# A change to a kernel

A Trainium2 kernel in raw Bass. Each change is traced through the code before it is run; then its result is given, and at the end why.

## The inputs

From the reference program:

~~~python
kernel_name = 'mk_macaron_d2_jaxref_r8_c3f962'
~~~

The reference program's inputs, by name, type and shape:

~~~text
L0_attn_x: float32 [16, 256, 128]
L0_attn_norm1_w: float32 [128]
L0_attn_Wx: float32 [128, 128]
L0_attn_Wy: float32 [128, 128]
L0_attn_conv_w: float32 [4, 128]
L0_attn_conv_b: float32 [128]
L0_attn_Wi: float32 [128, 128]
L0_attn_Wa: float32 [128, 128]
L0_attn_lam: float32 [128]
L0_attn_Wo: float32 [128, 128]
L0_attn_norm2_w: float32 [128]
L0_attn_Wg: float32 [128, 512]
L0_attn_Wu: float32 [128, 512]
L0_attn_Wd: float32 [512, 128]
L0_ffn_weight_q: int8 [128, 128]
L0_ffn_weight_scale: float32 [128]
L0_ffn_bias: float32 [128]
L1_attn_Wq: float32 [128, 128]
L1_attn_bq: float32 [128]
L1_attn_Wk: float32 [128, 128]
L1_attn_bk: float32 [128]
L1_attn_Wv: float32 [128, 128]
L1_attn_bv: float32 [128]
L1_attn_Wg: float32 [128, 128]
L1_attn_bg: float32 [128]
L1_attn_Wo: float32 [128, 128]
L1_attn_bo: float32 [128]
L1_ffn_Wg_s: float32 [256, 128]
L1_ffn_Wu_s: float32 [256, 128]
L1_ffn_Wd_s: float32 [128, 256]
L1_ffn_Wg: float32 [8, 256, 128]
L1_ffn_Wu: float32 [8, 256, 128]
L1_ffn_Wd: float32 [8, 128, 256]
L1_ffn_Wr: float32 [8, 128]
L1_ffn_rb: float32 [8]
~~~

## The kernel

This version passes the check below. Parts that the changes do not touch are left out, as marked.

~~~python
from contextlib import ExitStack
import concourse.bass as bass
from concourse import mybir
ALU = mybir.AluOpType
ACT = mybir.ActivationFunctionType
AX = mybir.AxisListType
# ... lines 7 to 12 stand in the diff
GROUP = 512
TILES = GROUP // P
GROUPS = TOKENS // GROUP
PAIRS = GROUPS // 2
SEQS = GROUP // S
HID = 512
HJ = HID // P
TAPS = 4
# ... lines 21 to 26 stand in the diff
C_CONST = 8.0
N1W, CW0, CB, LAM, N2W, BQ, BK, BG = 0, 1, 5, 6, 7, 8, 9, 10
# ... lines 29 to 44 stand in the diff
        rows = sb("rows", [P, NROWS])
        w_sq = sb("w_sq", [P, 5, P])
        w_gu = sb("w_gu", [P, 2, HID])
        w_dn = sb("w_dn", [P, HJ, P])
        a_sq = sb("a_sq", [P, 5, P])
# ... lines 50 to 59 stand in the diff
        wx_n = sb("wx_n", [P, 2, P])
        wgu_n = sb("wgu_n", [P, 2, HID])
# ... lines 62 to 65 left out
        def two(name, shape, dt=F32):
            return [sb(f"{name}{h}", shape, dt) for h in range(2)]
# ... lines 68 to 75 left out
        xn = two("xn", [P, TILES, P])
        xt = two("xt", [P, GROUP])
# ... lines 78 to 84 left out
        tt = two("tt", [P, TILES, P])
# ... lines 86 to 91 left out
        bufE = two("bufE", [P, GROUP])
        h1 = two("h1", [P, TILES, P])
# ... lines 94 to 99 stand in the diff
        tseg2 = two("tseg2", [P, GROUP // 2])
        probs = two("probs", [P, TILES, E_ROUTED])
# ... lines 102 to 109 stand in the diff
        s_load = sem("s_load")
        s_load2 = sem("s_load2")
        s_act_sp = sem("s_act_sp")
        s_const = sem("s_const")
        s_pool_const = sem("s_pool_const")
        s_act_const = sem("s_act_const")
        s_stats = sem("s_stats")
        s_mom = sem("s_mom"); s_mean = sem("s_mean")
        s_mv = sem("s_mv")
# ... lines 119 to 121 left out
        s_x = sem("s_x")
        s_xtr = sem("s_xtr")
        s_xt = sem("s_xt")
# ... lines 125 to 127 left out
        s_xb = sem("s_xb"); s_xp = sem("s_xp"); s_r2a = sem("s_r2a"); s_r2b = sem("s_r2b"); s_r2 = sem("s_r2")
        s_t = sem("s_t"); s_ttr = sem("s_ttr"); s_tx = sem("s_tx")
        s_conv = sem("s_conv"); s_y = sem("s_y"); s_gates = sem("s_gates"); s_sig = sem("s_sig")
        s_a = sem("s_a"); s_a2 = sem("s_a2"); s_om = sem("s_om"); s_sq = sem("s_sq"); s_ix = sem("s_ix")
        s_b = sem("s_b"); s_scan = sem("s_scan"); s_yb = sem("s_yb"); s_hy = sem("s_hy")
        s_mix = sem("s_mix"); s_h1 = sem("s_h1"); s_ss = sem("s_ss"); s_s2a = sem("s_s2a"); s_s2 = sem("s_s2")
        s_u = sem("s_u"); s_utr = sem("s_utr"); s_ut = sem("s_ut"); s_fg = sem("s_fg"); s_fu = sem("s_fu")
        s_gelu = sem("s_gelu"); s_hid = sem("s_hid"); s_ffn = sem("s_ffn"); s_xh = sem("s_xh")
        s_qkg = sem("s_qkg"); s_v = sem("s_v"); s_qk = sem("s_qk"); s_vb = sem("s_vb")
# ... lines 137 to 149 stand in the diff
            return buf[:, :].rearrange("p (b s) -> p b s", b=SEQS)
        def n(i, h, ph=0):
            return 2 * i + (h + 1 + GROUPS * ph)
# ... lines 153 to 156 left out
        def transposes(pe, ps, src, idn):
            for t in range(TILES):
                m = pe.transpose(ps[:, t * P:(t + 1) * P], src[:, t, :], idn)
# ... lines 160 to 167 stand in the diff
            for h in range(2):
                dve.wait_ge(s_stats, n(i, h, ph))
                dve.tensor_tensor(msum[h][:, :], stats[h][:, :, 1], stats[h][:, :, 4], ALU.add)
                dve.tensor_tensor(mdif[h][:, :], stats[h][:, :, 1], stats[h][:, :, 4], ALU.subtract)
                dve.tensor_tensor(m2[h][:, :], stats[h][:, :, 2], stats[h][:, :, 5], ALU.add).then_inc(s_mom, 1)
            for h in range(2):
                dve.wait_ge(s_mom, n(i, h, ph))
# ... lines 175 to 187 left out
        def ln_gpsimd(pool, i, ph):
            for h in range(2):
                pool.wait_ge(s_mv, n(i, h, ph))
                pool.tensor_tensor(ve[h][:, :], var[h][:, :], ln_eps[:, :], ALU.add).then_inc(s_ve, 1)
                pool.wait_ge(s_ve, n(i, h, ph))
                pool.tensor_tensor(rstd[h][:, :], ve[h][:, :], neg_half[:, :], ALU.pow).then_inc(s_rstd, 1)
# ... lines 194 to 224 stand in the diff
                dve.wait_ge(s_xn, n(i, h, ph))
                dve.tensor_reduce(amax[h][:, :], xn[h][:, :, :], AX.X, ALU.max,
                                  apply_absolute_value=True).then_inc(s_amax, 1)
            for h in range(2):
                dve.wait_ge(s_amax, n(i, h, p))
                dve.tensor_scalar(qs[h][:, :], amax[h][:, :], Q_EPS, 1.0 / 127.0, ALU.max, ALU.mult).then_inc(s_qs, 1)
# ... lines 231 to 325 left out
        def l0_gpsimd(pool, i, ph):
# ... lines 327 to 344 left out
            for h in range(2):
                pool.wait_ge(s_ss, n(i, h))
                pool.tensor_tensor(ss[h][:, :], ss[h][:, :], rms_eps[:, :], ALU.add).then_inc(s_s2a, 1)
                pool.wait_ge(s_s2a, n(i, h))
                pool.tensor_tensor(r2[h][:, :], ss[h][:, :], neg_half[:, :], ALU.pow).then_inc(s_s2, 1)
            for h in range(2):
                pool.wait_ge(s_h1, n(i, h))
                pool.tensor_tensor(xg(i, h), xg(i, h), h1[h][:, :, :], ALU.add).then_inc(s_xh, 1)
# ... lines 353 to 359 stand in the diff
            for h in range(2):
                pe.matmul(pb(h, 2)[:, :], wx_n[:, 1, :], xt[h][:, :], start=True, stop=True).then_inc(s_y, 1)
            for h in range(2):
                pe.wait_ge(s_conv, i * (2 * PAD) + (2 * (PAD - 1) + h + 1))
                pe.matmul(pb(h, 3)[:, :], w_sq[:, 3, :], xc[h][:, :, :], start=True, stop=True)
                pe.matmul(pb(h, 0)[:, :], w_sq[:, 2, :], xc[h][:, :, :], start=True, stop=True).then_inc(s_gates, 1)
            for h in range(2):
                pe.wait_ge(s_hy, n(i, h))
# ... lines 368 to 374 stand in the diff
                    if j >= 2:
                        pe.wait_ge(s_gelu, i * (2 * HJ) + (2 * (j - 2) + h + 1))
# ... lines 377 to 423 left out
        def route_vector(dve, i, p, ph):
# ... lines 425 to 436 left out
            for h in range(2):
                dve.wait_ge(s_cmp, n(i, h, p))
                dve.tensor_tensor(eq[h][:, :, :, :], eq[h][:, :, :, :],
                                  lower[:, None, :, :].to_broadcast([P, TILES, E_ROUTED, E_ROUTED]),
                                  ALU.mult).then_inc(s_cml, 1)
            for h in range(2):
                dve.wait_ge(s_cml, n(i, h, p))
                dve.tensor_tensor(gt[h][:, :, :, :], gt[h][:, :, :, :], eq[h][:, :, :, :], ALU.add).then_inc(s_cms, 1)
            for h in range(2):
                dve.wait_ge(s_cms, n(i, h, p))
# ... lines 447 to 534 stand in the diff
        def gla_vector(dve, i, ph):
            ln_vector(dve, i, ph)
            for h in range(2):
                dve.wait_ge(s_v, n(i, h))
                dve.tensor_tensor(hid[h][:, 0, :].rearrange("p (t d) -> p t d", t=TILES),
                                  pb(h, 0)[:, :].rearrange("p (t d) -> p t d", t=TILES),
                                  rows[:, None, R_BV:R_BV + P].to_broadcast([P, TILES, P]), ALU.add).then_inc(s_vb, 1)
# ... lines 542 to 580 left out
        def gla_gpsimd(pool, i, ph):
            ln_gpsimd(pool, i, ph)
            for h in range(2):
                pool.wait_ge(s_xn, n(i, h, ph))
                pool.tensor_tensor(xg(i, h), xg(i, h), rows[:, None, R_BO:R_BO + P].to_broadcast([P, TILES, P]),
                                   ALU.add).then_inc(s_xbo, 1)
# ... lines 587 to 632 left out
        def gla_scalar(act, i):
            xt_scalar(act, i, 1)
            for h in range(2):
# ... lines 636 to 638 left out
                act.activation(tseg[h][:, :], pb(h, 3)[:, :], ACT.Sigmoid, bias=cols[:, BG:BG + 1]).then_inc(s_qk, 1)
            for h in range(2):
                act.wait_ge(s_cross, n(i, h))
                act.activation(across[h][:, :, :], pb(h, 0)[:, 0:SEQS * P].rearrange("p (b c) -> p b c", b=SEQS),
                               ACT.Copy).then_inc(s_cc, 1)
# ... lines 644 to 659 stand in the diff
            dve.tensor_scalar(wx_n[:, :, :], w_sq[:, 0:2, :], cols[:, N1W:N1W + 1], None, ALU.mult)
            dve.tensor_scalar(wgu_n[:, :, :], w_gu[:, :, :], cols[:, N2W:N2W + 1], None, ALU.mult).then_inc(s_const, 1)
            dve.wait_ge(s_act_const, 1)
            dve.tensor_scalar(sp[:, 3:4], cols[:, LAM:LAM + 1], 0.0, sp[:, 2:3], ALU.max, ALU.add).then_inc(s_const, 1)
            dve.wait_ge(s_const, 2)
# ... lines 665 to 687 stand in the diff
            pool.wait_ge(s_pool_const, 1)
            pool.wait_ge(s_const, 1)
            with pool.Fori(0, PAIRS) as i:
                quant_gpsimd(pool, i, 0, 0)
            with pool.Fori(0, PAIRS) as i:
                l0_gpsimd(pool, i, 1)
            with pool.Fori(0, PAIRS) as i:
# ... lines 695 to 704 stand in the diff
            with pe.Fori(0, PAIRS) as i:
                quant_tensor(pe, i, 0)
            with pe.Fori(0, PAIRS) as i:
                l0_tensor(pe, i)
            with pe.Fori(0, PAIRS) as i:
                quant_tensor(pe, i, 1)
# ... lines 711 to 731 stand in the diff
            act.activation(sp[:, 1:2], sp[:, 0:1], ACT.Exp, scale=-1.0).then_inc(s_act_sp, 1)
            act.wait_ge(s_act_sp, 2)
            act.activation(sp[:, 2:3], sp[:, 1:2], ACT.Ln, bias=1.0).then_inc(s_act_const, 1)
            act.wait_ge(s_const, 3)
            with act.Fori(0, PAIRS) as i:
                quant_scalar(act, i, 0)
            with act.Fori(0, PAIRS) as i:
                l0_scalar(act, i)
            with act.Fori(0, PAIRS) as i:
# ... lines 741 to 754 stand in the diff
    from concourse.bass_utils import run_bass_kernel_spmd as run
    v = {k: np.asarray(a) for k, a in inputs.items()}
    c = np.ascontiguousarray
    def across(*vectors):
# ... lines 759 to 767 stand in the diff
        w = 1 << lv
        col = np.arange(64)[None, :] // w
# ... lines 770 to 776 stand in the diff
        "cols_in": np.stack([v["L0_attn_norm1_w"], *v["L0_attn_conv_w"], v["L0_attn_conv_b"], v["L0_attn_lam"],
                             v["L0_attn_norm2_w"], v["L1_attn_bq"], v["L1_attn_bk"], v["L1_attn_bg"]], axis=1),
# ... lines 779 to 781 left out
        "l0_dn": v["L0_attn_Wd"].reshape(HJ, P, D).transpose(1, 0, 2),
        "l1_sq": np.stack([v["L1_attn_" + k] for k in ("Wq", "Wk", "Wv", "Wg", "Wo")], axis=1),
# ... lines 784 to 798 stand in the diff
    got = r.results[0]["out"]
    return c(got.reshape(P, PAIRS, 2, TILES, D).transpose(1, 2, 3, 0, 4).reshape(B, S, D))
~~~

## The check

Each version is built for the chip and then run in the instruction-level simulator with its race detector on. The run must end, and the outputs must be finite and agree with the reference within bounds. A version can fail by a data race, a semaphore race, a deadlock, NaN or inf, wrong values, a read of memory that it has not written, or a refusal by the build. The simulator fills memory that was never written with NaN and refuses most reads of bytes that still belong to an earlier tile. The race detector takes semaphore waits and drains, with what follows from them, as order. Queue order serves between TensorE's matmuls and transposes, except in the row-tile case below; on another engine it does not order a compute instruction's write after an earlier compute instruction's read, whatever the distance. It also counts as data races, when nothing orders them, two engines on one PSUM bank and 32-partition quadrant, reads included; two matmuls from different row tiles of one tiling mode into one bank and quadrant; and two Pool instructions in which different Q7 cores both read or both write the same 16 partitions, the cores being counted from each operand's start partition. A wait on an engine's compute instruction covers its earlier compute instructions. Most reads of SBUF or PSUM bytes last written under another tensor's name are refused, padding included.

## Change 1, to the kernel above

~~~diff
--- before.py
+++ after.py
@@ -7,6 +7,7 @@
 F32 = mybir.dt.float32
 BF16 = mybir.dt.bfloat16
 I32 = mybir.dt.int32
+U8 = mybir.dt.uint8
 P = 128
 B, S, D = 16, 256, 128
 TOKENS = B * S
@@ -21,6 +22,12 @@
 PAD = TAPS - 1
 E_ROUTED, E_ALL, INNER = 8, 9, 256
 IJ = INNER // P
+SHARED = E_ROUTED
+TOP_K = 2
+NT = TOP_K * TOKENS // P + E_ROUTED
+REGION = TOKENS + P
+BLK = 4
+NB = NT // BLK
 LEVELS = 7
 LN_EPS, RMS_EPS, Q_EPS = 1e-5, 1e-6, 1e-6
 MAGIC = 1.5 * 2.0 ** 23
@@ -29,16 +36,42 @@
 NCOLS = 11
 R_WS, R_QB, R_BV, R_BO, R_RB = 0, P, 2 * P, 3 * P, 4 * P
 NROWS = 4 * P + E_ROUTED
+K_ID, K_BEFORE, K_LOWER, K_REGION, K_PAD, K_J, K_J128 = 0, P, 2 * P, 2 * P + 64, 2 * P + 72, 2 * P + 80, 2 * P + 80 + NT
+NCONST = 2 * P + 80 + 2 * NT
 def macaron_kernel(nc, x_in, wq64, cols_in, rows_in, l0_sq, l0_gu, l0_dn, l1_sq, moe_gu, moe_dn, moe_r,
-                   ident_in, masks_in, lower_in, out):
+                   consts_in, masks_in, rows_by_expert, rows_done, out):
     with ExitStack() as ctx:
         def sb(name, shape, dt=F32):
             return ctx.enter_context(nc.sbuf_tensor(name, shape, dt))
         def sem(name):
             return ctx.enter_context(nc.semaphore(name))
+        ctx.enter_context(nc.allow_low_precision(reason="whole numbers below 2^24"))
         x = sb("x", [P, PAIRS, 2, GROUP])
-        xt_all = sb("xt_all", [P, PAIRS, 2, GROUP])
-        cw = sb("cw", [P, PAIRS, 2, TILES * E_ALL])
+        first2 = sb("first2", [P, PAIRS, 2, TOP_K * TILES * E_ROUTED])
+        place = sb("place", [P, PAIRS, 2, TILES * E_ROUTED])
+        score = sb("score", [P, PAIRS, 2, TOP_K * TILES])
+        gidx = sb("gidx", [P, PAIRS, 2, TOP_K * TILES], I32)
+        carry = [sb(f"carry{h}", [P, E_ROUTED]) for h in range(2)]
+        cnt = sb("cnt", [P, E_ROUTED])
+        tl = sb("tl", [P, 4, E_ROUTED])
+        tiles_e = sb("tiles_e", [P, E_ROUTED])
+        cum = sb("cum", [P, E_ROUTED])
+        start_row = sb("start_row", [P, E_ROUTED])
+        padidx = sb("padidx", [P, E_ROUTED], I32)
+        cmp = sb("cmp", [P, NT, E_ROUTED])
+        cmpt = sb("cmpt", [P, NT, E_ROUTED])
+        etabf = sb("etabf", [P, NT])
+        stab = sb("stab", [P, NT])
+        rtabf = sb("rtabf", [P, NT])
+        etab = sb("etab", [P, NB, BLK], I32)
+        rtab = sb("rtab", [P, NB, BLK], I32)
+        comp = sb("comp", [P, PAIRS * 2, TILES * E_ROUTED])
+        comp2 = sb("comp2", [P, PAIRS * 2, TOP_K, TILES * E_ROUTED])
+        zeros = sb("zeros", [P, P])
+        ones8 = sb("ones8", [P, E_ROUTED])
+        half8 = sb("half8", [P, TOP_K * TILES])
+        ones_bf = sb("ones_bf", [P, P], BF16)
+        before_bf = sb("before_bf", [P, P], BF16)
         wq_int = sb("wq_int", [P, P, 2], I32)
         wq = sb("wq", [P, P], BF16)
         cols = sb("cols", [P, NCOLS])
@@ -50,10 +83,12 @@
         e_gu = sb("e_gu", [P, E_ALL, 2, INNER])
         e_dn = sb("e_dn", [P, E_ALL, IJ, P])
         w_r = sb("w_r", [P, E_ROUTED])
-        ident = sb("ident", [P, P])
+        consts = sb("consts", [P, NCONST])
+        ident = consts[:, K_ID:K_ID + P]
         ident_bf = sb("ident_bf", [P, P], BF16)
-        masks = sb("masks", [P, (LEVELS - 1) * 256 + GROUP], I32)
-        lower = sb("lower", [P, E_ROUTED, E_ROUTED])
+        masks = sb("masks", [P, (LEVELS - 1) * 256 + GROUP], U8)
+        lower = consts[:, K_LOWER:K_LOWER + 64].rearrange("p (e j) -> p e j", e=E_ROUTED)
+        region = consts[:, K_REGION:K_REGION + E_ROUTED]
         neg_half = sb("neg_half", [P, TILES])
         ln_eps = sb("ln_eps", [P, TILES])
         rms_eps = sb("rms_eps", [P, TILES])
@@ -94,6 +129,7 @@
         ss = two("ss", [P, TILES])
         gate = two("gate", [P, HJ, GROUP])
         hid = two("hid", [P, HJ, GROUP])
+        masks_wide = hid[0][:, :, :].rearrange("p j c -> p (j c)").bitcast(I32)
         at = two("at", [P, GROUP])
         across = two("across", [P, SEQS, P])
         tseg = two("tseg", [P, GROUP])
@@ -102,8 +138,20 @@
         gt = two("gt", [P, TILES, E_ROUTED, E_ROUTED])
         eq = two("eq", [P, TILES, E_ROUTED, E_ROUTED])
         rank = two("rank", [P, TILES, E_ROUTED])
-        sg = two("sg", [P, GROUP])
-        eh = [[sb(f"eh{a}{j}", [P, GROUP]) for j in range(IJ)] for a in range(2)]
+        chosen = two("chosen", [P, TILES, E_ROUTED], BF16)
+        slot = two("slot", [P, TILES, E_ROUTED])
+        slotf = two("slotf", [P, TOP_K, TILES, E_ROUTED])
+        scoref = two("scoref", [P, TOP_K, TILES, E_ROUTED])
+        sidx = two("sidx", [P, TOP_K * TILES], I32)
+        gi = two("gi", [P, TOP_K * TILES], I32)
+        sc = two("sc", [P, TOP_K * TILES])
+        got = two("got", [P, TOP_K * TILES, P])
+        tin = [sb(f"tin{k}", [P, P]) for k in range(BLK)]
+        tout = [sb(f"tout{k}", [P, P]) for k in range(BLK)]
+        tint = two("tint", [P, P])
+        tsil = two("tsil", [P, INNER])
+        thid = two("thid", [P, INNER])
+        thidt = two("thidt", [P, IJ, P])
         bank = [ctx.enter_context(nc.psum_tensor(f"bank{i}", [P, GROUP], F32)) for i in range(8)]
         def pb(h, k):
             return bank[4 * h + k]
@@ -137,13 +185,26 @@
         s_q0 = sem("s_q0"); s_lvl = sem("s_lvl"); s_upd = sem("s_upd")
         s_pred = sem("s_pred"); s_cross = sem("s_cross"); s_cc = sem("s_cc"); s_o = sem("s_o")
         s_oc = sem("s_oc"); s_op = sem("s_op"); s_xbo = sem("s_xbo"); s_dg = sem("s_dg")
-        s_xta = sem("s_xta"); s_rl = sem("s_rl"); s_rlb = sem("s_rlb"); s_pr = sem("s_pr"); s_cmp = sem("s_cmp")
-        s_cml = sem("s_cml"); s_cms = sem("s_cms"); s_rank = sem("s_rank"); s_rk2 = sem("s_rk2")
-        s_cw = sem("s_cw")
-        s_eg = sem("s_eg"); s_eu = sem("s_eu")
-        s_silu = sem("s_silu"); s_eh = sem("s_eh"); s_ed = sem("s_ed"); s_acc = sem("s_acc")
+        s_rl = sem("s_rl"); s_rlb = sem("s_rlb"); s_pr = sem("s_pr"); s_cmp = sem("s_cmp")
+        s_cml = sem("s_cml"); s_cms = sem("s_cms"); s_rank = sem("s_rank"); s_first2 = sem("s_first2")
+        s_pref = sem("s_pref"); s_slot = sem("s_slot"); s_prod = sem("s_prod"); s_idx = sem("s_idx")
+        s_place = sem("s_place")
+        s_scat = [sem(f"s_scat{h}") for h in range(2)]
+        s_tab = sem("s_tab")
+        s_zero = sem("s_zero"); s_zfill = sem("s_zfill"); s_pad = sem("s_pad")
+        s_sg = sem("s_sg"); s_su = sem("s_su"); s_silu = sem("s_silu"); s_sh = sem("s_sh"); s_sd = sem("s_sd")
+        s_xsh = sem("s_xsh")
+        s_gi = sem("s_gi"); s_sc = sem("s_sc"); s_add0 = sem("s_add0"); s_add1 = sem("s_add1")
+        s_got = [sem(f"s_got{h}") for h in range(2)]
+        s_in = [sem(f"s_in{k}") for k in range(BLK)]
+        s_st = [sem(f"s_st{k}") for k in range(BLK)]
+        s_tt = sem("s_tt"); s_ttc = sem("s_ttc"); s_tgu = sem("s_tgu"); s_tsil = sem("s_tsil")
+        s_thid = sem("s_thid"); s_tht = sem("s_tht"); s_thc = sem("s_thc"); s_tdn = sem("s_tdn")
+        s_tyc = sem("s_tyc")
         s_out = sem("s_out")
-        LOADS = 14
+        LOADS = 13
+        rows_done_flat = rows_done
+        rows_done = rows_done.rearrange("(b k p) d -> p b k d", b=NB, k=BLK)
         def xg(i, h):
             return x[:, i, h, :].rearrange("p (t d) -> p t d", t=TILES)
         def seqs(buf):
@@ -160,8 +221,6 @@
             return m
         def ln_vector(dve, i, ph):
             for h in range(2):
-                if ph:
-                    dve.wait_ge(s_x, n(i, h, ph - 1))
                 for t in range(TILES):
                     m = dve.bn_stats(stats[h][:, t, :], xg(i, h)[:, t, :])
                 m.then_inc(s_stats, 1)
@@ -194,31 +253,12 @@
         def xt_tensor(pe, i, ph, k):
             for h in range(2):
                 pe.wait_ge(s_xn, n(i, h, ph))
-                transposes(pe, pb(h, 0), xn[h], ident[:, :]).then_inc(s_xtr, 1)
+                transposes(pe, pb(h, 0), xn[h], ident).then_inc(s_xtr, 1)
         def xt_scalar(act, i, k):
             for h in range(2):
                 act.wait_ge(s_xtr, n(i, h, k))
                 act.activation(xt[h][:, :], pb(h, 0)[:, :], ACT.Copy).then_inc(s_xt, 1)
         block = ctx.enter_context(nc.Block())
-        @block.sync
-        def _(sp_):
-            for g in range(PAIRS):
-                sp_.dma_start(x[:, g, :, :], x_in[:, g, :, :]).then_inc(s_load, 16)
-            for dst, src in ((cols, cols_in), (rows, rows_in), (ident, ident_in),
-                             (masks, masks_in)):
-                sp_.dma_start(dst[:, :], src).then_inc(s_load, 16)
-            sp_.dma_start(wq_int[:, :, :], wq64.bitcast(I32).rearrange("p (n w) -> p n w", w=2)).then_inc(s_load, 16)
-            sp_.dma_start(lower[:, :, :], lower_in).then_inc(s_load, 16)
-            sp_.dma_start(w_sq[:, :, :], l0_sq).then_inc(s_load, 16)
-            sp_.dma_start(w_gu[:, :, :], l0_gu).then_inc(s_load, 16)
-            sp_.dma_start(w_dn[:, :, :], l0_dn).then_inc(s_load, 16)
-            sp_.dma_start(w_r[:, :], moe_r).then_inc(s_load, 16)
-            sp_.dma_start(a_sq[:, :, :], l1_sq).then_inc(s_load2, 16)
-            sp_.dma_start(e_gu[:, :, :, :], moe_gu).then_inc(s_load2, 16)
-            sp_.dma_start(e_dn[:, :, :, :], moe_dn).then_inc(s_load2, 16)
-            sp_.wait_ge(s_x, GROUPS * 6)
-            sp_.dma_start(out, x[:, :, :, :]).then_inc(s_out, 16)
-            sp_.wait_ge(s_out, 16)
         def quant_vector(dve, i, p, ph):
             ln_vector(dve, i, ph)
             for h in range(2):
@@ -353,7 +393,7 @@
         def l0_tensor(pe, i):
             for h in range(2):
                 pe.wait_ge(s_t, n(i, h))
-                transposes(pe, pb(h, 0), tt[h], ident[:, :]).then_inc(s_ttr, 1)
+                transposes(pe, pb(h, 0), tt[h], ident).then_inc(s_ttr, 1)
             for h in range(2):
                 pe.wait_ge(s_tx, n(i, h))
                 pe.matmul(pb(h, 1)[:, :], wx_n[:, 0, :], xt[h][:, :], start=True, stop=True).then_inc(s_xb, 1)
@@ -368,7 +408,7 @@
                 tile_mm(pe, pb(h, 1), bufE[h], w_sq[:, 4, :]).then_inc(s_mix, 1)
             for h in range(2):
                 pe.wait_ge(s_u, n(i, h))
-                transposes(pe, pb(h, 3), tt[h], ident[:, :]).then_inc(s_utr, 1)
+                transposes(pe, pb(h, 3), tt[h], ident).then_inc(s_utr, 1)
             for j in range(HJ):
                 for h in range(2):
                     pe.wait_ge(s_ut, n(i, h))
@@ -447,88 +487,272 @@
                 dve.tensor_reduce(rank[h][:, :, :], gt[h][:, :, :, :], AX.X, ALU.add).then_inc(s_rank, 1)
             for h in range(2):
                 dve.wait_ge(s_rank, n(i, h, p))
-                dve.tensor_scalar(rank[h][:, :, :], rank[h][:, :, :], 2.0, 0.5, ALU.is_lt, ALU.mult).then_inc(s_rk2, 1)
-            for h in range(2):
-                dve.wait_ge(s_rk2, n(i, h, p))
-                cwg = cw[:, i, h, :].rearrange("p (t e) -> p t e", t=TILES)
-                dve.tensor_tensor(cwg[:, :, 1:], rank[h][:, :, :], probs[h][:, :, :], ALU.mult).then_inc(s_cw, 1)
+                f2 = first2[:, i, h, :].rearrange("p (r t e) -> p r t e", r=TOP_K, t=TILES)
+                for r in range(TOP_K):
+                    dve.tensor_scalar(f2[:, r, :, :], rank[h][:, :, :], float(r), None, ALU.is_equal)
+                dve.tensor_scalar(chosen[h][:, :, :], rank[h][:, :, :], float(TOP_K), None, ALU.is_lt).then_inc(s_first2, 1)
+            for h in range(2):
+                dve.wait_ge(s_pref, n(i, h, p))
+                dve.wait_ge(s_slot, 2 * i + (h + 1 + (GROUPS + 1) * p))
+                pref = pb(h, 1)[:, 0:(TILES + 1) * E_ROUTED].rearrange("p (t e) -> p t e", e=E_ROUTED)
+                dve.tensor_tensor(slot[h][:, :, :], pref[:, 0:TILES, :],
+                                  carry[h][:, None, :].to_broadcast([P, TILES, E_ROUTED]), ALU.add)
+                dve.tensor_tensor(carry[1 - h][:, :], carry[h][:, :], pref[:, TILES, :], ALU.add).then_inc(s_slot, 1)
+            for h in range(2):
+                dve.wait_ge(s_slot, 2 * i + (h + 2 + (GROUPS + 1) * p))
+                f2 = first2[:, i, h, :].rearrange("p (r t e) -> p r t e", r=TOP_K, t=TILES)
+                bc = [P, TOP_K, TILES, E_ROUTED]
+                dve.tensor_tensor(slotf[h][:, :, :, :], f2, slot[h][:, None, :, :].to_broadcast(bc), ALU.mult)
+                dve.tensor_tensor(scoref[h][:, :, :, :], f2, probs[h][:, None, :, :].to_broadcast(bc),
+                                  ALU.mult).then_inc(s_prod, 1)
+            for h in range(2):
+                dve.wait_ge(s_prod, n(i, h, p))
+                dve.tensor_reduce(sidx[h][:, :], slotf[h][:, :, :, :].rearrange("p r t e -> p (r t) e"), AX.X, ALU.add)
+                dve.tensor_reduce(score[:, i, h, :], scoref[h][:, :, :, :].rearrange("p r t e -> p (r t) e"),
+                                  AX.X, ALU.add).then_inc(s_idx, 1)
+            for j in range(IJ):
+                for h in range(2):
+                    dve.wait_ge(s_silu, 2 * IJ * i + (2 * j + h + 1 + GROUPS * IJ * p))
+                    dve.wait_ge(s_su, 2 * IJ * i + (2 * j + h + 1 + GROUPS * IJ * p))
+                    dve.tensor_tensor(hid[h][:, j, :], gate[h][:, j, :], pb(h, 3)[:, :], ALU.mult).then_inc(s_sh, 1)
+            for h in range(2):
+                dve.wait_ge(s_sd, n(i, h, p))
+                dve.scalar_tensor_tensor(out=x[:, i, h, :], in0=pb(h, 0)[:, :], scalar=0.5, in1=x[:, i, h, :],
+                                         op0=ALU.mult, op1=ALU.add).then_inc(s_xsh, 1)
+            for h in range(2):
+                dve.wait_ge(s_scat[h], 16 * TOP_K * TILES * (i + (1 + PAIRS * p)))
         def route_gpsimd(pool, i, p, ph):
             ln_gpsimd(pool, i, ph)
             for h in range(2):
-                pool.wait_ge(s_xt, n(i, h, [0, 2][p]))
-                pool.tensor_copy(xt_all[:, i, h, :], xt[h][:, :]).then_inc(s_xta, 1)
+                pool.wait_ge(s_idx, n(i, h, p))
+                pool.tensor_tensor(place[:, i, h, :].rearrange("p (t e) -> p t e", t=TILES), slot[h][:, :, :],
+                                   region[:, None, :].to_broadcast([P, TILES, E_ROUTED]), ALU.subtract).then_inc(s_place, 1)
+                for r in range(TOP_K):
+                    for t in range(TILES):
+                        k = r * TILES + t
+                        pool.indirect_dma_start(out=rows_by_expert, out_offset=bass.IndirectOffsetOnAxis(
+                            ap=sidx[h][:, k:k + 1], axis=0), in_=xn[h][:, t, :], in_offset=None).then_inc(s_scat[h], 16)
         def route_tensor(pe, i, p, ph):
             xt_tensor(pe, i, ph, [0, 2][p])
             for h in range(2):
                 pe.wait_ge(s_xt, n(i, h, [0, 2][p]))
                 tile_mm(pe, pb(h, 1), xt[h], w_r[:, :], E_ROUTED).then_inc(s_rl, 1)
+            def shared_up(j, h):
+                if j:
+                    pe.wait_ge(s_sh, 2 * IJ * i + (2 * (j - 1) + h + 1 + GROUPS * IJ * p))
+                pe.matmul(pb(h, 2)[:, :], e_gu[:, SHARED, 0, j * P:(j + 1) * P], xt[h][:, :],
+                          start=True, stop=True).then_inc(s_sg, 1)
+                pe.matmul(pb(h, 3)[:, :], e_gu[:, SHARED, 1, j * P:(j + 1) * P], xt[h][:, :],
+                          start=True, stop=True).then_inc(s_su, 1)
+            shared_up(0, 0)
+            shared_up(0, 1)
+            for h in range(2):
+                pe.wait_ge(s_first2, n(i, h, p))
+                for t in range(TILES + 1):
+                    dst = pb(h, 1)[:, t * E_ROUTED:(t + 1) * E_ROUTED]
+                    for u in range(t):
+                        m = pe.matmul(dst, ones_bf[:, :], chosen[h][:, u, :], start=(u == 0), stop=(u == t - 1 and t == TILES))
+                    if t < TILES:
+                        pe.matmul(dst, before_bf[:, :], chosen[h][:, t, :], start=(t == 0), stop=True)
+                m.then_inc(s_pref, 1)
+            for j in range(1, IJ):
+                for h in range(2):
+                    shared_up(j, h)
+            for h in range(2):
+                pe.wait_ge(s_sh, 2 * IJ * i + (2 * (IJ - 1) + h + 1 + GROUPS * IJ * p))
+                for t in range(TILES):
+                    for j in range(IJ):
+                        m = pe.matmul(pb(h, 0)[:, t * P:(t + 1) * P], hid[h][:, j, t * P:(t + 1) * P],
+                                      e_dn[:, SHARED, j, :], start=(j == 0), stop=(j == IJ - 1))
+                m.then_inc(s_sd, 1)
         def route_scalar(act, i, p):
             xt_scalar(act, i, [0, 2][p])
             for h in range(2):
                 act.wait_ge(s_rlb, n(i, h, p))
                 act.activation(probs[h][:, :, :], probs[h][:, :, :], ACT.Sigmoid).then_inc(s_pr, 1)
-        STEPS = 2 * E_ALL
-        G_BANK, U_BANK, Y_BANK = (0, 1), (2, 3), (4, 5)
-        def unit(i, p, st, j):
-            return i * (STEPS * IJ) + (st * IJ + j + p * PAIRS * STEPS * IJ)
-        def step_no(i, p, st):
-            return i * STEPS + (st + p * PAIRS * STEPS)
-        def moe_tensor(pe, i, p):
-            def up(st):
-                h, e = divmod(st, E_ALL)
+            for j in range(IJ):
+                for h in range(2):
+                    act.wait_ge(s_sg, 2 * IJ * i + (2 * j + h + 1 + GROUPS * IJ * p))
+                    act.activation(gate[h][:, j, :], pb(h, 2)[:, :], ACT.Silu).then_inc(s_silu, 1)
+        TAB = 10
+        def tables_vector(dve, p):
+            k = [TAB * p]
+            def done(ins):
+                k[0] += 1
+                ins.then_inc(s_tab, 1)
+                dve.wait_ge(s_tab, k[0])
+            def over_e(a, w):
+                return a[:, None, :].to_broadcast([P, w, E_ROUTED])
+            dve.wait_ge(s_slot, (GROUPS + 1) * (p + 1))
+            done(dve.tensor_tensor(cnt[:, :], carry[0][:, :], region, ALU.subtract))
+            dve.tensor_tensor(padidx[:, :], cnt[:, :], consts[:, K_PAD:K_PAD + E_ROUTED], ALU.add)
+            done(dve.tensor_scalar(tl[:, 0, :], cnt[:, :], 1.0 / P, (P / 2 - 0.5) / P, ALU.mult, ALU.add))
+            done(dve.tensor_scalar(tl[:, 1, :], tl[:, 0, :], MAGIC, None, ALU.add))
+            done(dve.tensor_scalar(tiles_e[:, :], tl[:, 1, :], -MAGIC, None, ALU.add))
+            done(dve.tensor_tensor_scan(cum[:, :], ones8[:, :], tiles_e[:, :], 0.0, ALU.mult, ALU.add))
+            dve.tensor_tensor(tl[:, 2, :], cum[:, :], tiles_e[:, :], ALU.subtract)
+            done(dve.tensor_tensor(cmp[:, :, :], consts[:, K_J:K_J + NT, None].to_broadcast([P, NT, E_ROUTED]),
+                                   over_e(cum, NT), ALU.is_ge))
+            dve.tensor_scalar(start_row[:, :], tl[:, 2, :], float(P), None, ALU.mult)
+            dve.tensor_tensor(cmpt[:, :, :], cmp[:, :, :], over_e(tiles_e, NT), ALU.mult)
+            dve.tensor_reduce(etab[:, :, :].rearrange("p a b -> p (a b)"), cmp[:, :, :], AX.X, ALU.add)
+            done(dve.tensor_reduce(etabf[:, :], cmp[:, :, :], AX.X, ALU.add))
+            dve.tensor_reduce(stab[:, :], cmpt[:, :, :], AX.X, ALU.add)
+            dve.wait_ge(s_place, GROUPS * (p + 1))
+            dve.tensor_tensor(comp[:, :, :].rearrange("p g (t e) -> p (g t) e", e=E_ROUTED),
+                              place[:, :, :, :].rearrange("p a h (t e) -> p (a h t) e", e=E_ROUTED),
+                              over_e(start_row, PAIRS * 2 * TILES), ALU.add)
+            done(dve.scalar_tensor_tensor(out=rtabf[:, :], in0=etabf[:, :], scalar=float(REGION),
+                                          in1=consts[:, K_J128:K_J128 + NT], op0=ALU.mult, op1=ALU.add))
+            dve.scalar_tensor_tensor(out=rtab[:, :, :].rearrange("p a b -> p (a b)"), in0=stab[:, :], scalar=-float(P),
+                                     in1=rtabf[:, :], op0=ALU.mult, op1=ALU.add)
+            done(dve.tensor_tensor(comp2[:, :, :, :],
+                                   first2[:, :, :, :].rearrange("p a h (r c) -> p (a h) r c", r=TOP_K),
+                                   comp[:, :, None, :].to_broadcast([P, PAIRS * 2, TOP_K, TILES * E_ROUTED]), ALU.mult))
+            done(dve.tensor_reduce(gidx[:, :, :, :].rearrange("p a h k -> p (a h k)"),
+                                   comp2[:, :, :, :].rearrange("p g r (t e) -> p (g r t) e", e=E_ROUTED), AX.X, ALU.add))
+        def pad_gpsimd(pool, p):
+            pool.wait_ge(s_tab, TAB * p + 2)
+            for e in range(E_ROUTED):
+                pool.indirect_dma_start(out=rows_by_expert, out_offset=bass.IndirectOffsetOnAxis(
+                    ap=padidx[:, e:e + 1], axis=0), in_=zeros[:, 0:P], in_offset=None).then_inc(s_pad, 16)
+        def lag(i, k, d):
+            b, kk = (i, k - d) if k >= d else (i - 1, k - d + BLK)
+            if isinstance(i, int) and not 0 <= b < NB:
+                return None
+            return b, kk
+        def cnt_at(b, k, p, back=0):
+            if isinstance(b, int):
+                v = BLK * b + k + 1 - back + NT * p
+                return v if v > 0 else None
+            return b * BLK + (k + 1 - back + NT * p)
+        def wait_tiles(eng, s, v):
+            if v is not None:
+                eng.wait_ge(s, v)
+        def over_blocks(eng, block_of):
+            block_of(0)
+            with eng.Fori(1, NB) as i:
+                block_of(i)
+            block_of(NB)
+        def experts_sync(sp_, p):
+            sp_.wait_ge(s_scat[0], 16 * TOP_K * TILES * PAIRS * (p + 1))
+            sp_.wait_ge(s_scat[1], 16 * TOP_K * TILES * PAIRS * (p + 1))
+            sp_.wait_ge(s_pad, 16 * E_ROUTED * (p + 1))
+            sp_.wait_ge(s_tab, TAB * (p + 1))
+            def block_of(i):
+                for k in range(BLK):
+                    if isinstance(i, int) and i >= NB:
+                        continue
+                    row = sp_.value_load(rtab[0:1, i, k:k + 1], min_val=0, max_val=E_ROUTED * REGION + (E_ROUTED - 1) * P)
+                    v = cnt_at(i, k, p, BLK)
+                    wait_tiles(sp_, s_tt, v)
+                    sp_.dma_start(tin[k][:, :], rows_by_expert[bass.ds(row, P), :]).then_inc(s_in[k], 16)
+            over_blocks(sp_, block_of)
+        def experts_tensor(pe, p):
+            def transpose_in(b, k):
+                pe.wait_ge(s_in[k], b * 16 + 16 * (1 + NB * p))
+                wait_tiles(pe, s_ttc, cnt_at(b, k, p, 2))
+                pe.transpose(bank[2 + k % 2][:, 0:P], tin[k][:, :], ident).then_inc(s_tt, 1)
+            def up(b, k):
+                e = pe.value_load(etab[0:1, b, k:k + 1], min_val=0, max_val=E_ROUTED)
+                wait_tiles(pe, s_ttc, cnt_at(b, k, p))
+                wait_tiles(pe, s_thid, cnt_at(b, k, p, 2))
+                pe.matmul(bank[k % 2][:, :], tint[k % 2][:, :],
+                          e_gu[:, e, :, :].rearrange("p a n -> p (a n)"), start=True, stop=True).then_inc(s_tgu, 1)
+            def transpose_hidden(b, k):
+                wait_tiles(pe, s_thid, cnt_at(b, k, p))
+                wait_tiles(pe, s_thc, cnt_at(b, k, p, 2))
                 for j in range(IJ):
-                    pe.wait_ge(s_silu, unit(i, p, st, j) + 1)
-                    pe.matmul(bank[G_BANK[j]][:, :], e_gu[:, e, 0, j * P:(j + 1) * P], xt_all[:, i, h, :],
-                              start=True, stop=True).then_inc(s_eg, 1)
-                    pe.wait_ge(s_eh, unit(i, p, st, j) + 1)
-                    pe.matmul(bank[U_BANK[j]][:, :], e_gu[:, e, 1, j * P:(j + 1) * P], xt_all[:, i, h, :],
-                              start=True, stop=True).then_inc(s_eu, 1)
-            def down(st):
-                e = st % E_ALL
-                pe.wait_ge(s_eh, unit(i, p, st, IJ - 1) + 3)
-                pe.wait_ge(s_acc, step_no(i, p, st) + 1)
-                y = bank[Y_BANK[st % 2]]
-                for t in range(TILES):
-                    for j in range(IJ):
-                        m = pe.matmul(y[:, t * P:(t + 1) * P], eh[st % 2][j][:, t * P:(t + 1) * P], e_dn[:, e, j, :],
-                                      start=(j == 0), stop=(j == IJ - 1))
-                m.then_inc(s_ed, 1)
-            up(0)
-            for st in range(1, STEPS):
-                up(st)
-                down(st - 1)
-            down(STEPS - 1)
-        def moe_scalar(act, i, p):
-            for st in range(STEPS):
+                    m = pe.transpose(bank[4 + k % 2][:, j * P:(j + 1) * P], thid[k % 2][:, j * P:(j + 1) * P], ident)
+                m.then_inc(s_tht, 1)
+            def down(b, k):
+                e = pe.value_load(etab[0:1, b, k:k + 1], min_val=0, max_val=E_ROUTED)
+                wait_tiles(pe, s_thc, cnt_at(b, k, p))
+                wait_tiles(pe, s_tyc, cnt_at(b, k, p, 2))
                 for j in range(IJ):
-                    act.wait_ge(s_eg, unit(i, p, st, j) + 1)
-                    act.wait_ge(s_eh, unit(i, p, st, j) + 1)
-                    act.activation(sg[j][:, :], bank[G_BANK[j]][:, :], ACT.Silu).then_inc(s_silu, 1)
-        def moe_vector(dve, i, p):
-            def hidden(st):
-                for j in range(IJ):
-                    dve.wait_ge(s_silu, unit(i, p, st, j) + 3)
-                    dve.wait_ge(s_eu, unit(i, p, st, j) + 1)
-                    if st >= 2:
-                        dve.wait_ge(s_ed, step_no(i, p, st - 2) + 1)
-                    dve.tensor_tensor(eh[st % 2][j][:, :], sg[j][:, :], bank[U_BANK[j]][:, :], ALU.mult).then_inc(s_eh, 1)
-            def add(st):
-                h, e = divmod(st, E_ALL)
-                dve.wait_ge(s_ed, step_no(i, p, st) + 1)
-                dve.wait_ge(s_acc, step_no(i, p, st) + 2)
-                for t in range(TILES):
-                    m = dve.scalar_tensor_tensor(out=xg(i, h)[:, t, :], in0=bank[Y_BANK[st % 2]][:, t * P:(t + 1) * P],
-                                                 scalar=cw[:, i, h, t * E_ALL + e:t * E_ALL + e + 1],
-                                                 in1=xg(i, h)[:, t, :], op0=ALU.mult, op1=ALU.add)
-                m.then_inc(s_acc, 1)
-                if e == E_ALL - 1:
-                    dve.wait_ge(s_acc, step_no(i, p, st) + 3)
-                    dve.sem_inc(s_x, 1)
-            hidden(0)
-            for st in range(1, STEPS):
-                hidden(st)
-                add(st - 1)
-            add(STEPS - 1)
+                    m = pe.matmul(bank[6 + k % 2][:, 0:P], thidt[k % 2][:, j, :], e_dn[:, e, j, :],
+                                  start=(j == 0), stop=(j == IJ - 1))
+                m.then_inc(s_tdn, 1)
+            pe.wait_ge(s_tab, TAB * (p + 1))
+            pe.wait_ge(s_xsh, GROUPS * (p + 1))
+            def block_of(i):
+                for k in range(BLK):
+                    for d, stage in enumerate((transpose_in, up, transpose_hidden, down)):
+                        at_ = lag(i, k, d)
+                        if at_:
+                            stage(*at_)
+            over_blocks(pe, block_of)
+        def experts_scalar(act, p):
+            def silu(b, k):
+                wait_tiles(act, s_tgu, cnt_at(b, k, p))
+                wait_tiles(act, s_thid, cnt_at(b, k, p, 2))
+                act.activation(tsil[k % 2][:, :], bank[k % 2][:, 0:INNER], ACT.Silu).then_inc(s_tsil, 1)
+            def copy_hidden(b, k):
+                wait_tiles(act, s_tht, cnt_at(b, k, p))
+                wait_tiles(act, s_tdn, cnt_at(b, k, p, 2))
+                act.activation(thidt[k % 2][:, :, :], bank[4 + k % 2][:, 0:INNER].rearrange("p (j c) -> p j c", j=IJ),
+                               ACT.Copy).then_inc(s_thc, 1)
+            def store(b, k):
+                wait_tiles(act, s_tyc, cnt_at(b, k, p))
+                act.dma_start(rows_done[:, b, k, :], tout[k][:, :]).then_inc(s_st[k], 16)
+            def block_of(i):
+                for k in range(BLK):
+                    for d, stage in ((1, silu), (2, copy_hidden), (4, store)):
+                        at_ = lag(i, k, d)
+                        if at_:
+                            stage(*at_)
+            over_blocks(act, block_of)
+        def experts_vector(dve, p):
+            def copy_in(b, k):
+                wait_tiles(dve, s_tt, cnt_at(b, k, p))
+                wait_tiles(dve, s_tgu, cnt_at(b, k, p, 2))
+                dve.tensor_copy(tint[k % 2][:, :], bank[2 + k % 2][:, 0:P]).then_inc(s_ttc, 1)
+            def hidden(b, k):
+                wait_tiles(dve, s_tsil, cnt_at(b, k, p))
+                wait_tiles(dve, s_tht, cnt_at(b, k, p, 2))
+                dve.tensor_tensor(thid[k % 2][:, :], tsil[k % 2][:, :], bank[k % 2][:, INNER:2 * INNER],
+                                  ALU.mult).then_inc(s_thid, 1)
+            def copy_out(b, k):
+                wait_tiles(dve, s_tdn, cnt_at(b, k, p))
+                if not (isinstance(b, int) and b == 0 and p == 0):
+                    dve.wait_ge(s_st[k], b * 16 + 16 * NB * p)
+                dve.tensor_copy(tout[k][:, :], bank[6 + k % 2][:, 0:P]).then_inc(s_tyc, 1)
+            def block_of(i):
+                for k in range(BLK):
+                    for d, stage in ((0, copy_in), (1, hidden), (3, copy_out)):
+                        at_ = lag(i, k, d)
+                        if at_:
+                            stage(*at_)
+            over_blocks(dve, block_of)
+        def fetch_vector(dve, i, p, after=None):
+            for h in range(2):
+                if after is not None:
+                    dve.wait_ge(s_add1, n(after, h))
+                dve.tensor_copy(gi[h][:, :], gidx[:, i, h, :]).then_inc(s_gi, 1)
+        def fetch_gpsimd(pool, i, p):
+            for h in range(2):
+                pool.wait_ge(s_gi, n(i, h, p))
+                pool.tensor_tensor(sc[h][:, :], score[:, i, h, :], half8[:, :], ALU.mult).then_inc(s_sc, 1)
+                for k in range(TOP_K * TILES):
+                    pool.indirect_dma_start(out=got[h][:, k, :], out_offset=None, in_=rows_done_flat,
+                                            in_offset=bass.IndirectOffsetOnAxis(ap=gi[h][:, k:k + 1], axis=0)
+                                            ).then_inc(s_got[h], 16)
+        def stored(pool, p):
+            for k in range(BLK):
+                pool.wait_ge(s_st[k], 16 * NB * (p + 1))
+        def combine_vector(dve, i, p):
+            for r in range(TOP_K):
+                for h in range(2):
+                    if r == 0:
+                        dve.wait_ge(s_sc, n(i, h, p))
+                        dve.wait_ge(s_got[h], 16 * TOP_K * TILES * (i + (1 + PAIRS * p)))
+                    else:
+                        dve.wait_ge(s_add0, n(i, h, p))
+                    for t in range(TILES):
+                        k = r * TILES + t
+                        m = dve.scalar_tensor_tensor(out=xg(i, h)[:, t, :], in0=got[h][:, k, :], scalar=sc[h][:, k:k + 1],
+                                                     in1=xg(i, h)[:, t, :], op0=ALU.mult, op1=ALU.add)
+                    m.then_inc(s_add1 if r else s_add0, 1)
         COPIES = LEVELS + 1
         def halves(buf, w):
             return buf[:, :].rearrange("p (b two r) -> p b two r", two=2, r=w)
@@ -644,16 +868,41 @@
             for h in range(2):
                 act.wait_ge(s_o, n(i, h))
                 act.activation(bufE[h][:, :], pb(h, 1)[:, :], ACT.Copy).then_inc(s_oc, 1)
+        @block.sync
+        def _(sp_):
+            for g in range(PAIRS):
+                sp_.dma_start(x[:, g, :, :], x_in[:, g, :, :]).then_inc(s_load, 16)
+            for dst, src in ((cols, cols_in), (rows, rows_in), (consts, consts_in)):
+                sp_.dma_start(dst[:, :], src).then_inc(s_load, 16)
+            sp_.dma_start(wq_int[:, :, :], wq64.bitcast(I32).rearrange("p (n w) -> p n w", w=2)).then_inc(s_load, 16)
+            sp_.dma_start(masks_wide, masks_in).then_inc(s_load, 16)
+            sp_.dma_start(w_sq[:, :, :], l0_sq).then_inc(s_load, 16)
+            sp_.dma_start(w_gu[:, :, :], l0_gu).then_inc(s_load, 16)
+            sp_.dma_start(w_dn[:, :, :], l0_dn).then_inc(s_load, 16)
+            sp_.dma_start(w_r[:, :], moe_r).then_inc(s_load, 16)
+            sp_.dma_start(a_sq[:, :, :], l1_sq).then_inc(s_load2, 16)
+            sp_.dma_start(e_gu[:, :, :, :], moe_gu).then_inc(s_load2, 16)
+            sp_.dma_start(e_dn[:, :, :, :], moe_dn).then_inc(s_load2, 16)
+            sp_.wait_ge(s_zero, 1)
+            for e in range(E_ROUTED):
+                first = E_ROUTED * REGION + e * P
+                sp_.dma_start(rows_by_expert[first:first + P, :], zeros[:, :]).then_inc(s_zfill, 16)
+            sp_.wait_ge(s_zfill, 16 * E_ROUTED)
+            experts_sync(sp_, 0)
+            experts_sync(sp_, 1)
+            sp_.wait_ge(s_add1, GROUPS * 2)
+            sp_.dma_start(out, x[:, :, :, :]).then_inc(s_out, 16)
+            sp_.wait_ge(s_out, 16)
         @block.vector
         def _(dve):
-            dve.sem_inc(s_eh, 2)
-            dve.sem_inc(s_acc, 2)
             for h in range(2):
                 dve.memset(at[h][:, :], 0.0)
                 dve.memset(xp[h][:, :, 0:PAD], 0.0)
             dve.wait_ge(s_load, 16 * LOADS)
             dve.tensor_copy(wq[:, :], wq_int[:, :, 0])
-            dve.tensor_copy(ident_bf[:, :], ident[:, :])
+            dve.tensor_copy(ident_bf[:, :], ident)
+            dve.tensor_copy(masks[:, :], masks_wide)
+            dve.tensor_copy(before_bf[:, :], consts[:, K_BEFORE:K_BEFORE + P])
             for t in range(TILES):
                 dve.tensor_scalar(half_ws[:, t, :], rows[:, R_WS:R_WS + P], 0.5, None, ALU.mult)
                 dve.tensor_scalar(half_qb[:, t, :], rows[:, R_QB:R_QB + P], 0.5, None, ALU.mult)
@@ -665,23 +914,45 @@
             dve.tensor_scalar(decay[:, :], sp[:, 3:4], -C_CONST, None, ALU.mult).then_inc(s_const, 1)
             with dve.Fori(0, PAIRS) as i:
                 quant_vector(dve, i, 0, 0)
+            dve.wait_ge(s_x, GROUPS)
             with dve.Fori(0, PAIRS) as i:
                 l0_vector(dve, i, 1)
+            dve.wait_ge(s_x, 2 * GROUPS)
             with dve.Fori(0, PAIRS) as i:
                 quant_vector(dve, i, 1, 2)
+            dve.wait_ge(s_x, 3 * GROUPS)
+            dve.tensor_copy(carry[0][:, :], region).then_inc(s_slot, 1)
             with dve.Fori(0, PAIRS) as i:
                 route_vector(dve, i, 0, 3)
-            with dve.Fori(0, PAIRS) as i:
-                moe_vector(dve, i, 0)
-            with dve.Fori(0, PAIRS) as i:
+            tables_vector(dve, 0)
+            experts_vector(dve, 0)
+            fetch_vector(dve, 0, 0)
+            def recurrence(i, more):
+                combine_vector(dve, i, 0)
+                if more:
+                    fetch_vector(dve, i + 1, 0, after=i)
+                else:
+                    dve.wait_ge(s_add1, n(i, 1))
                 gla_vector(dve, i, 4)
+            with dve.Fori(0, PAIRS - 1) as i:
+                recurrence(i, True)
+            recurrence(PAIRS - 1, False)
+            dve.wait_ge(s_tab, TAB)
+            dve.wait_ge(s_x, 4 * GROUPS)
+            dve.tensor_copy(carry[0][:, :], region).then_inc(s_slot, 1)
             with dve.Fori(0, PAIRS) as i:
                 route_vector(dve, i, 1, 5)
+            tables_vector(dve, 1)
+            experts_vector(dve, 1)
             with dve.Fori(0, PAIRS) as i:
-                moe_vector(dve, i, 1)
+                fetch_vector(dve, i, 1)
+                combine_vector(dve, i, 1)
         @block.gpsimd
         def _(pool):
-            pool.memset(cw[:, :, :, :], 0.5)
+            pool.memset(zeros[:, :], 0.0).then_inc(s_zero, 1)
+            pool.memset(ones8[:, :], 1.0)
+            pool.memset(half8[:, :], 0.5)
+            pool.memset(ones_bf[:, :], 1.0)
             pool.memset(ln_eps[:, :], LN_EPS)
             pool.memset(rms_eps[:, :], RMS_EPS)
             pool.memset(neg_half[:, :], -0.5).then_inc(s_pool_const, 1)
@@ -695,10 +966,19 @@
                 quant_gpsimd(pool, i, 1, 2)
             with pool.Fori(0, PAIRS) as i:
                 route_gpsimd(pool, i, 0, 3)
-            with pool.Fori(0, PAIRS) as i:
+            pad_gpsimd(pool, 0)
+            stored(pool, 0)
+            fetch_gpsimd(pool, 0, 0)
+            with pool.Fori(0, PAIRS - 1) as i:
+                fetch_gpsimd(pool, i + 1, 0)
                 gla_gpsimd(pool, i, 4)
+            gla_gpsimd(pool, PAIRS - 1, 4)
             with pool.Fori(0, PAIRS) as i:
                 route_gpsimd(pool, i, 1, 5)
+            pad_gpsimd(pool, 1)
+            stored(pool, 1)
+            with pool.Fori(0, PAIRS) as i:
+                fetch_gpsimd(pool, i, 1)
         @block.tensor
         def _(pe):
             pe.wait_ge(s_const, 1)
@@ -711,21 +991,14 @@
             pe.wait_ge(s_load2, 48)
             with pe.Fori(0, PAIRS) as i:
                 route_tensor(pe, i, 0, 3)
-            pe.wait_ge(s_cw, GROUPS)
-            pe.wait_ge(s_xta, GROUPS)
-            with pe.Fori(0, PAIRS) as i:
-                moe_tensor(pe, i, 0)
+            experts_tensor(pe, 0)
             with pe.Fori(0, PAIRS) as i:
                 gla_tensor(pe, i, 4)
             with pe.Fori(0, PAIRS) as i:
                 route_tensor(pe, i, 1, 5)
-            pe.wait_ge(s_cw, 2 * GROUPS)
-            pe.wait_ge(s_xta, 2 * GROUPS)
-            with pe.Fori(0, PAIRS) as i:
-                moe_tensor(pe, i, 1)
+            experts_tensor(pe, 1)
         @block.scalar
         def _(act):
-            act.sem_inc(s_silu, 2)
             act.wait_ge(s_load, 16 * LOADS)
             act.activation(sp[:, 0:1], cols[:, LAM:LAM + 1], ACT.Abs).then_inc(s_act_sp, 1)
             act.wait_ge(s_act_sp, 1)
@@ -741,14 +1014,12 @@
                 quant_scalar(act, i, 1)
             with act.Fori(0, PAIRS) as i:
                 route_scalar(act, i, 0)
-            with act.Fori(0, PAIRS) as i:
-                moe_scalar(act, i, 0)
+            experts_scalar(act, 0)
             with act.Fori(0, PAIRS) as i:
                 gla_scalar(act, i)
             with act.Fori(0, PAIRS) as i:
                 route_scalar(act, i, 1)
-            with act.Fori(0, PAIRS) as i:
-                moe_scalar(act, i, 1)
+            experts_scalar(act, 1)
 def kernel(**inputs):
     import numpy as np
     import concourse.bacc as bacc
@@ -759,9 +1030,9 @@
         return c(np.broadcast_to(np.concatenate(vectors)[None, :], (P, sum(len(a) for a in vectors))))
     def tokens(a):
         return a.reshape(PAIRS, 2, TILES, P, D).transpose(3, 0, 1, 2, 4).reshape(P, PAIRS, 2, GROUP)
-    gate_up = np.stack([np.concatenate([v["L1_ffn_Wg_s"][None], v["L1_ffn_Wg"]]),
-                        np.concatenate([v["L1_ffn_Wu_s"][None], v["L1_ffn_Wu"]])], axis=1)
-    down = np.concatenate([v["L1_ffn_Wd_s"][None], v["L1_ffn_Wd"]])
+    gate_up = np.stack([np.concatenate([v["L1_ffn_Wg"], v["L1_ffn_Wg_s"][None]]),
+                        np.concatenate([v["L1_ffn_Wu"], v["L1_ffn_Wu_s"][None]])], axis=1)
+    down = np.concatenate([v["L1_ffn_Wd"], v["L1_ffn_Wd_s"][None]])
     row = np.arange(P)[:, None]
     levels = []
     for lv in range(LEVELS - 1):
@@ -770,7 +1041,12 @@
         levels.append(np.tile((row // w == 2 * col), (1, TILES)))
     levels.append(np.tile(row == np.arange(P)[None, :], (1, TILES)))
     masks = np.concatenate(levels, axis=1).astype(np.int32)
-    lower = np.tile((np.arange(E_ROUTED)[None, :] < np.arange(E_ROUTED)[:, None])[None], (P, 1, 1)).astype(np.float32)
+    ee = np.arange(E_ROUTED)
+    region = np.tile(ee * REGION, (P, 1))
+    consts = np.concatenate([np.eye(P), row < np.arange(P)[None, :],
+                             np.tile((ee[None, :] < ee[:, None]).reshape(1, -1), (P, 1)),
+                             region, region + row, np.tile(np.arange(NT), (P, 1)),
+                             np.tile(np.arange(NT) * P, (P, 1))], axis=1).astype(np.float32)
     arrays = {
         "x_in": tokens(v["L0_attn_x"].reshape(TOKENS, D)),
         "wq64": v["L0_ffn_weight_q"].T.astype(np.int64),
@@ -784,15 +1060,16 @@
         "moe_gu": gate_up.transpose(3, 0, 1, 2),
         "moe_dn": down.transpose(2, 0, 1).reshape(IJ, P, E_ALL, D).transpose(1, 2, 0, 3),
         "moe_r": v["L1_ffn_Wr"].T,
-        "ident_in": np.eye(P, dtype=np.float32),
+        "consts_in": consts,
         "masks_in": masks,
-        "lower_in": lower,
     }
     nc = bacc.Bacc("TRN2", target_bir_lowering=False, num_devices=1)
     args, feed = [], {}
     for name, a in arrays.items():
         feed[name] = c(a)
         args.append(nc.dram_tensor(name, a.shape, mybir.dt.from_np(a.dtype), kind="ExternalInput").ap())
+    args.append(nc.dram_tensor("rows_by_expert", ((E_ROUTED + 1) * REGION, D), F32, kind="Internal").ap())
+    args.append(nc.dram_tensor("rows_done", (NT * P, D), F32, kind="Internal").ap())
     args.append(nc.dram_tensor("out", (P, PAIRS, 2, GROUP), F32, kind="ExternalOutput").ap())
     macaron_kernel(nc, *args)
     r = run(nc, [feed], core_ids=[0])
~~~

### Trace

1. The hunks, in order.
 - Constants: U8, NT = 2*4096/128+8 = 72, REGION = 4224, BLK = 4, NB = 18, and K_* offsets with NCONST = 480.
 - SBUF: xt_all, cw, sg, eh, ident and lower go. Routing tables, got, tin/tout, tint/tsil/thid/thidt and consts come. masks becomes U8, loaded through a hid[0] view.
 - Semaphores: moe ones are replaced by s_slot, s_pref, s_scat, s_tab, s_t*, s_in, s_st, s_got, s_add*; LOADS is 13.
 - ln_vector drops its s_x wait. The sync block moves down.
 - route_*: ranks, prefix matmuls in pb(h,1), scatters, and the shared expert in pb(h,2), pb(h,3), pb(h,0).
 - tables_vector, pad_gpsimd and experts_* (all eight banks) are new, as are fetch and combine.
 - Engine blocks and host arrays are rewired; two Internal DRAM tensors are added.

2. Load count. x gives 4, cols/rows/consts 3, wq_int 1, masks_wide 1, w_sq/w_gu/w_dn/w_r 4: 13 in all, equal to LOADS. s_load2 keeps 3 loads for the wait of 48. masks_wide holds 4*512 = 2048 words and the masks are 6*256+512 = 2048. The copy to U8 precedes `s_const`, so later writers of hid follow it. The lines that use masks are left out.

3. Space. Removed per partition: 16384+1152+512+256+6144+4096+8192 = 36736 bytes. Added is about 37120: got 8192, cmp/cmpt 4608, tin/tout 4096, tint/tsil/thid/thidt 7168, consts 1920, and the small tables. Growth is about 0.4 KiB; the total cannot be formed from the printed lines.

4. Does ln_vector still see finished x? Before l0, quant 1 and route 0, vector waits s_x for 8, 16 and 24. Before route 1 it waits 32, as gla adds the fourth eight. Inside recurrence, fetch_vector waits `s_add1, n(after, h)` for both h before gla; the last trip waits n(3,1) = 8. That closes x.

5. s_slot. The initial copy makes 1. i=0,h=0 waits 1 and makes 2; h=1 waits 2 and makes 3; i=1,h=0 waits 3; i=3,h=1 ends at 9. Pass 1 copies to 10 and first waits 10. tables wait 9 and 18. carry[1] is rewritten at the next h=0 only after the wait that covers its reader.

6. Prefix matmuls. before[k,m] is 1 for k<m, so lhsT.T @ rhs gives an exclusive prefix. For t=1 the ones matmul starts and before_bf accumulates; each column group finishes before the next start, so cleared bits in that bank hurt nothing. Column group 4 is the total, whose last instruction increments s_pref. The bank's earlier logits are read before s_first2. 0/1 in bf16 is exact.

7. Do next-pair writes race with Pool or DMA readers? xn and sidx are read by scatters, and vector ends with s_scat[h] at 128*(i+1), all that were issued. slot is read by Pool's place instruction, which a DMA completion alone might not cover; however the next pair's ln has Pool instructions with s_rstd after it, and normalisation depends on them before slot is rewritten. The exact wait is in left-out lines. slotf and scoref: s_idx gated the scatters already waited for. hid and pb(h,0) are released through s_sd and the next ln chain. pb(h,2)/pb(h,3) reuse waits s_sh, which itself followed s_silu.

8. Shared expert order. Tensor issues up(0,*), prefix, up(1,*), down. Vector does first2, waits pref, then hid j=0, which releases up(1). No cycle. s_sh reaches 16 per pass, matching GROUPS*IJ.

9. Tables. done calls: cnt, tl0, tl1, tiles_e, cum, cmp, etabf, rtabf, comp2, gidx = 10 = TAB. padidx sits between 1 and 2, and Pool waits 2. start_row and cmpt lie before 7; stab before 8; comp before 8; rtab before 9. Every dependent read has a later wait that covers its producer. Rounding: cnt 0 gives 0.496 to 0, 1 gives 0.504 to 1, 128 gives 1.496 to 1, 129 to 2. It is the ceiling.

10. Indices. For tile j, etab counts j>=cum; rtab = e*4224+128*j-128*(tiles before). Past the total, e=8 and the row is 33792+128*(j-total), with total at least 64, so offset at most 7*128: the zero-filled rows exactly. Pad rows reach 4096+127 = 4223 < 4224. Every loaded row of a last partial tile is scattered or padded. gidx uses place + start_row, the row in rows_done. K order r*4+t matches score and got.

11. DRAM ordering. Zero fill rows, scatter rows and pad rows are disjoint, though no semaphore orders the zero fill with the scatters and pads of pass 0. Whether overlap is judged on the actual indices is not shown; on actual rows no byte is shared. Each DMA's destination indices are unique. Loads wait both s_scat, s_pad, s_zfill and s_tab. Pass 1 scatters follow pass 0 loads through s_in, s_tt and the vector chain. Gathers wait s_st[k] at 288, then 576.

12. Expert pipeline, tile t. Tensor: transpose(t), up(t-1), transpose_hidden(t-2), down(t-3). Scalar: silu(t-1), copy_hidden(t-2), store(t-4). Vector: copy_in(t), hidden(t-1), copy_out(t-3). Each write waits the reader of t-2: bank 2+k%2 on s_ttc, bank k%2 on s_thid, bank 4+k%2 on s_thc, bank 6+k%2 on s_tyc, tint on s_tgu, tsil on s_thid, thid on s_tht, thidt on s_tdn. silu and hidden read one bank on two engines, but hidden waits s_tsil. No collision.

13. Trips. i=0: k=0 runs transpose only; k=3 runs all four stages, down(0,0). i=1,k=0: up(0,3), transpose_hidden(0,2), down(0,1), whose back wait is 0+0, harmless. Middle i=9,k=3: down(9,0) waits s_thc 37. i=18: only lags below 18 remain, among them down(17,1..3) and stores k=0..3. tin reuse at i=1,k=0 waits s_tt 1. tout[k] waits s_st[k] at 16*b. No cycle: every wait points to an earlier step or to a preceding stage of the same step.

14. fetch and combine. Pool fetches pair 0, then i+1 before gla(i); vector supplies gi(i+1) after combine(i), before gla(i). got, sc and gi are rewritten only after s_add1 or a later vector instruction. s_got per trip is 128. In pass 1 the gi copy follows combine in the queue, and Pool's wait on it covers the combine reads; gi's DMA readers were waited by s_got. s_add1 ends at 16, as sync waits.

15. Constants written by Pool (ones_bf, ones8, half8, zeros) precede s_pool_const, and reach tensor and vector through Pool's ln increments. Integer outputs are under the low-precision permission. PSUM operands of vector and scalar in the added code are fp32, and Pool reads SBUF only. Expert weights put the shared one at index 8, as SHARED says; 0.5 scales both routed and shared terms.

16. No fault was found on the printed lines. The riskiest new access is the scatter into rows_by_expert followed by dynamic tile loads, closed by the s_scat, s_pad, s_zfill and s_tab waits in the sync queue. Remaining doubts are space growth of a few hundred bytes, and whether scatters and zero fill are judged by real rows. The forecast is a pass.

Verdict before the run: it passes the check (chance of passing: 77 in 100).

### Result

The version passed the check.

## Why change 1 passed

A near version failed with a data race:

~~~text
RaceCondition: Single-core race (core 0)
READ(x) without proper synchronization with prior op WRITE(x) which is DVE instruction #1366, but this READ is only synchronized with DVE instructions through #1365.
[cut]
~~~

From that version to this one:

~~~diff
--- before.py
+++ after.py
@@ -195,5 +195,5 @@
         s_sg = sem("s_sg"); s_su = sem("s_su"); s_silu = sem("s_silu"); s_sh = sem("s_sh"); s_sd = sem("s_sd")
         s_xsh = sem("s_xsh")
-        s_gi = sem("s_gi"); s_sc = sem("s_sc"); s_add0 = sem("s_add0")
+        s_gi = sem("s_gi"); s_sc = sem("s_sc"); s_add0 = sem("s_add0"); s_add1 = sem("s_add1")
         s_got = [sem(f"s_got{h}") for h in range(2)]
         s_in = [sem(f"s_in{k}") for k in range(BLK)]
@@ -728,5 +728,5 @@
             for h in range(2):
                 if after is not None:
-                    dve.wait_ge(s_x, n(after, h, 3))
+                    dve.wait_ge(s_add1, n(after, h))
                 dve.tensor_copy(gi[h][:, :], gidx[:, i, h, :]).then_inc(s_gi, 1)
         def fetch_gpsimd(pool, i, p):
@@ -753,5 +753,5 @@
                         m = dve.scalar_tensor_tensor(out=xg(i, h)[:, t, :], in0=got[h][:, k, :], scalar=sc[h][:, k:k + 1],
                                                      in1=xg(i, h)[:, t, :], op0=ALU.mult, op1=ALU.add)
-                    m.then_inc(s_x if r else s_add0, 1)
+                    m.then_inc(s_add1 if r else s_add0, 1)
         COPIES = LEVELS + 1
         def halves(buf, w):
@@ -891,5 +891,5 @@
             experts_sync(sp_, 0)
             experts_sync(sp_, 1)
-            sp_.wait_ge(s_x, GROUPS * 6)
+            sp_.wait_ge(s_add1, GROUPS * 2)
             sp_.dma_start(out, x[:, :, :, :]).then_inc(s_out, 16)
             sp_.wait_ge(s_out, 16)
@@ -933,5 +933,5 @@
                     fetch_vector(dve, i + 1, 0, after=i)
                 else:
-                    dve.wait_ge(s_x, n(i, 1, 3))
+                    dve.wait_ge(s_add1, n(i, 1))
                 gla_vector(dve, i, 4)
             with dve.Fori(0, PAIRS - 1) as i:
@@ -939,5 +939,5 @@
             recurrence(PAIRS - 1, False)
             dve.wait_ge(s_tab, TAB)
-            dve.wait_ge(s_x, 5 * GROUPS)
+            dve.wait_ge(s_x, 4 * GROUPS)
             dve.tensor_copy(carry[0][:, :], region).then_inc(s_slot, 1)
             with dve.Fori(0, PAIRS) as i:
~~~

The easiest place to break is `recurrence`, where `combine_vector(i)` and `gla_vector(i)` both update x in alternation. A count on one semaphore stands for particular combine writes only if nothing else raises it there or the count takes in the other increments.

Here combine's last round increments `s_add1`. Both `dve.wait_ge(s_add1, n(after, h))` and the last trip's `dve.wait_ge(s_add1, n(i, 1))` count combine's increments alone: 2 after pair 0, 8 after pair 3.

The near version incremented `s_x` there and waited for `s_x` at `n(after, h, 3)`. `s_x` stands at 24 before the loop, combine(0) makes it 26, and the recurrence layer adds its own two per pair (increment lines left out), giving up to 28. For pair 1 the waits are 27 and 28, so they can pass before combine(1) finishes.

Its message fits: a READ of x is synchronized only through DVE #1365 while the WRITE is #1366. The pair is not named. Likely it is a combine `scalar_tensor_tensor` write and a later x read such as `bn_stats`, since `ln_vector` has no x wait of its own now.

The rule comes from the code's counts and from the Vector page: queue order alone does not make a same-engine read after a write safe.

On a chip. No chip run of this version is shown, and a pass in the simulator leaves that open.

The trace in hindsight. Step 4 decided it: it found that `fetch_vector` waits `s_add1, n(after, h)` for both halves and that the last trip waits 8, which recounts correctly. It did not ask why combine uses a semaphore apart from `s_x`, the point that the near version exposes. Step 14's "s_add1 ends at 16" also holds. 

Step 7 rested on left-out lines for the reuse of slot, and steps 2 and 15 left uses of masks and part of the constants' ordering to unprinted lines. The pass settles step 16's doubts for this check: the tensors fit, and scatters and zero fill raised no race.

To carry over. When a change interleaves two stages that used to run in separate loops and both increment one semaphore, recount each wait from the second trip on, to see whether the other stage's increments can meet it before the intended write is done.
